# First raw-Bass version of the DLRM tower: table preparation, one-hot and indirect lookups, pairwise interactions and a three-layer MLP over five hand-synchronised engines

A Trainium2 kernel in raw Bass, reviewed for correctness before it was run.

## The reference

~~~python
import numpy as np
import jax
import jax.numpy as jnp
def _softmax(x, axis=-1):
    return jax.nn.softmax(x, axis=axis)
def _gelu(x):
    return jax.nn.gelu(x, approximate=True)
def _silu(x):
    return jax.nn.silu(x)
def _sigmoid(x):
    return jax.nn.sigmoid(x)
def _layernorm(x, axis=-1, eps=1e-05):
    m = jnp.mean(x, axis=axis, keepdims=True)
    v = jnp.var(x, axis=axis, keepdims=True)
    return (x - m) / jnp.sqrt(v + eps)
def _scatter_add(tgt, idx, src, axis=0):
    return tgt.at[idx].add(src)
def _segment_sum(src, seg, n):
    return jax.ops.segment_sum(src, seg, n)
kernel_name = 'mk_dlrm_tower_d1_rec_r8_887ed9'
def setup_inputs(seed: int=0):
    np.random.seed(seed)
    _w = jnp.asarray
    def _rec_inputs():
        import jax
        import jax.numpy as jnp
        _tk = jax.random.key(seed)
        ids = jnp.stack([jax.random.randint(jax.random.fold_in(_tk, 200 + f), (2048,), 0, v, jnp.int32) for f, v in enumerate([1250, 125000, 12500, 1000, 12500, 12500, 12500, 1000, 1250, 1000, 1000, 1000, 12500, 1000, 1250, 1000, 12500, 1000, 12500, 12500, 1250, 1000, 1000, 12500, 1000, 1000])], axis=1)
        tbl_0 = 0.05 * jax.random.normal(jax.random.fold_in(_tk, 500 + 0), (1250, 128), jnp.float32)
        tbl_1 = 0.05 * jax.random.normal(jax.random.fold_in(_tk, 500 + 1), (125000, 128), jnp.float32)
        tbl_2 = 0.05 * jax.random.normal(jax.random.fold_in(_tk, 500 + 2), (12500, 128), jnp.float32)
        tbl_3 = 0.05 * jax.random.normal(jax.random.fold_in(_tk, 500 + 3), (1000, 128), jnp.float32)
        tbl_4 = 0.05 * jax.random.normal(jax.random.fold_in(_tk, 500 + 4), (12500, 128), jnp.float32)
        tbl_5 = 0.05 * jax.random.normal(jax.random.fold_in(_tk, 500 + 5), (12500, 128), jnp.float32)
        tbl_6 = 0.05 * jax.random.normal(jax.random.fold_in(_tk, 500 + 6), (12500, 128), jnp.float32)
        tbl_7 = 0.05 * jax.random.normal(jax.random.fold_in(_tk, 500 + 7), (1000, 128), jnp.float32)
        tbl_8 = 0.05 * jax.random.normal(jax.random.fold_in(_tk, 500 + 8), (1250, 128), jnp.float32)
        tbl_9 = 0.05 * jax.random.normal(jax.random.fold_in(_tk, 500 + 9), (1000, 128), jnp.float32)
        tbl_10 = 0.05 * jax.random.normal(jax.random.fold_in(_tk, 500 + 10), (1000, 128), jnp.float32)
        tbl_11 = 0.05 * jax.random.normal(jax.random.fold_in(_tk, 500 + 11), (1000, 128), jnp.float32)
        tbl_12 = 0.05 * jax.random.normal(jax.random.fold_in(_tk, 500 + 12), (12500, 128), jnp.float32)
        tbl_13 = 0.05 * jax.random.normal(jax.random.fold_in(_tk, 500 + 13), (1000, 128), jnp.float32)
        tbl_14 = 0.05 * jax.random.normal(jax.random.fold_in(_tk, 500 + 14), (1250, 128), jnp.float32)
        tbl_15 = 0.05 * jax.random.normal(jax.random.fold_in(_tk, 500 + 15), (1000, 128), jnp.float32)
        tbl_16 = 0.05 * jax.random.normal(jax.random.fold_in(_tk, 500 + 16), (12500, 128), jnp.float32)
        tbl_17 = 0.05 * jax.random.normal(jax.random.fold_in(_tk, 500 + 17), (1000, 128), jnp.float32)
        tbl_18 = 0.05 * jax.random.normal(jax.random.fold_in(_tk, 500 + 18), (12500, 128), jnp.float32)
        tbl_19 = 0.05 * jax.random.normal(jax.random.fold_in(_tk, 500 + 19), (12500, 128), jnp.float32)
        tbl_20 = 0.05 * jax.random.normal(jax.random.fold_in(_tk, 500 + 20), (1250, 128), jnp.float32)
        tbl_21 = 0.05 * jax.random.normal(jax.random.fold_in(_tk, 500 + 21), (1000, 128), jnp.float32)
        tbl_22 = 0.05 * jax.random.normal(jax.random.fold_in(_tk, 500 + 22), (1000, 128), jnp.float32)
        tbl_23 = 0.05 * jax.random.normal(jax.random.fold_in(_tk, 500 + 23), (12500, 128), jnp.float32)
        tbl_24 = 0.05 * jax.random.normal(jax.random.fold_in(_tk, 500 + 24), (1000, 128), jnp.float32)
        tbl_25 = 0.05 * jax.random.normal(jax.random.fold_in(_tk, 500 + 25), (1000, 128), jnp.float32)
        _rk = jax.random.fold_in(_tk, 7)
        r_dense_features = -0.000520686 + 1.00062 * jax.random.normal(jax.random.fold_in(_rk, 101), (2048, 128), jnp.float32)
        W_top1 = 0.0405887 * jax.random.normal(jax.random.fold_in(_tk, 801), (607, 512), jnp.float32)
        W_top2 = 0.0441942 * jax.random.normal(jax.random.fold_in(_tk, 802), (512, 256), jnp.float32)
        W_top3 = 0.0625 * jax.random.normal(jax.random.fold_in(_tk, 803), (256, 1), jnp.float32)
        b_top1 = jnp.zeros((512,), jnp.float32)
        b_top2 = jnp.zeros((256,), jnp.float32)
        return (r_dense_features, ids, tbl_0, tbl_1, tbl_2, tbl_3, tbl_4, tbl_5, tbl_6, tbl_7, tbl_8, tbl_9, tbl_10, tbl_11, tbl_12, tbl_13, tbl_14, tbl_15, tbl_16, tbl_17, tbl_18, tbl_19, tbl_20, tbl_21, tbl_22, tbl_23, tbl_24, tbl_25, W_top1, b_top1, W_top2, b_top2, W_top3)
    r_dense_features, ids, tbl_0, tbl_1, tbl_2, tbl_3, tbl_4, tbl_5, tbl_6, tbl_7, tbl_8, tbl_9, tbl_10, tbl_11, tbl_12, tbl_13, tbl_14, tbl_15, tbl_16, tbl_17, tbl_18, tbl_19, tbl_20, tbl_21, tbl_22, tbl_23, tbl_24, tbl_25, W_top1, b_top1, W_top2, b_top2, W_top3 = _rec_inputs()
    def _L0_rec_setup():
        import jax, jax.numpy as jnp
        import numpy as np
        NUM_SPARSE = 26
        EMBED_DIM = 128
        BATCH = 2048
        key = jax.random.key(seed)
        k1, k2 = jax.random.split(key)
        dense_features = jax.random.normal(k1, (BATCH, EMBED_DIM), dtype=jnp.float32)
        sparse_features = jax.random.normal(k2, (BATCH, NUM_SPARSE, EMBED_DIM), dtype=jnp.float32)
        return {'dense_features': dense_features, 'sparse_features': sparse_features}
    _L0_rec_all = _L0_rec_setup()
    _L0_rec_in = {k: v for k, v in _L0_rec_all.items() if k in ()}
    del _L0_rec_all
    return {'r_dense_features': r_dense_features, 'ids': ids, 'tbl_0': tbl_0, 'tbl_1': tbl_1, 'tbl_2': tbl_2, 'tbl_3': tbl_3, 'tbl_4': tbl_4, 'tbl_5': tbl_5, 'tbl_6': tbl_6, 'tbl_7': tbl_7, 'tbl_8': tbl_8, 'tbl_9': tbl_9, 'tbl_10': tbl_10, 'tbl_11': tbl_11, 'tbl_12': tbl_12, 'tbl_13': tbl_13, 'tbl_14': tbl_14, 'tbl_15': tbl_15, 'tbl_16': tbl_16, 'tbl_17': tbl_17, 'tbl_18': tbl_18, 'tbl_19': tbl_19, 'tbl_20': tbl_20, 'tbl_21': tbl_21, 'tbl_22': tbl_22, 'tbl_23': tbl_23, 'tbl_24': tbl_24, 'tbl_25': tbl_25, 'W_top1': W_top1, 'b_top1': b_top1, 'W_top2': W_top2, 'b_top2': b_top2, 'W_top3': W_top3}
def reference(r_dense_features, ids, tbl_0, tbl_1, tbl_2, tbl_3, tbl_4, tbl_5, tbl_6, tbl_7, tbl_8, tbl_9, tbl_10, tbl_11, tbl_12, tbl_13, tbl_14, tbl_15, tbl_16, tbl_17, tbl_18, tbl_19, tbl_20, tbl_21, tbl_22, tbl_23, tbl_24, tbl_25, W_top1, b_top1, W_top2, b_top2, W_top3):
    import jax
    import jax.numpy as jnp
    def _L0_rec_ref(dense_features, sparse_features):
        import jax, jax.numpy as jnp
        import numpy as np
        NUM_SPARSE = 26
        EMBED_DIM = 128
        BATCH = 2048
        F = NUM_SPARSE + 1
        combined = jnp.concatenate([dense_features[:, None, :], sparse_features], axis=1)
        interactions = jnp.einsum('bfd,bgd->bfg', combined, combined)
        iu, ju = jnp.triu_indices(F, k=1)
        interactions_flat = interactions[:, iu, ju]
        return jnp.concatenate([dense_features, interactions_flat], axis=1)
    e = jnp.stack([tbl_0[ids[:, 0]], tbl_1[ids[:, 1]], tbl_2[ids[:, 2]], tbl_3[ids[:, 3]], tbl_4[ids[:, 4]], tbl_5[ids[:, 5]], tbl_6[ids[:, 6]], tbl_7[ids[:, 7]], tbl_8[ids[:, 8]], tbl_9[ids[:, 9]], tbl_10[ids[:, 10]], tbl_11[ids[:, 11]], tbl_12[ids[:, 12]], tbl_13[ids[:, 13]], tbl_14[ids[:, 14]], tbl_15[ids[:, 15]], tbl_16[ids[:, 16]], tbl_17[ids[:, 17]], tbl_18[ids[:, 18]], tbl_19[ids[:, 19]], tbl_20[ids[:, 20]], tbl_21[ids[:, 21]], tbl_22[ids[:, 22]], tbl_23[ids[:, 23]], tbl_24[ids[:, 24]], tbl_25[ids[:, 25]]], axis=1)
    z = _L0_rec_ref(r_dense_features, e)
    z = z.reshape(z.shape[0], -1)
    h = jnp.concatenate([z, r_dense_features], axis=1)
    h = jnp.maximum(h @ W_top1 + b_top1, 0.0)
    h = jnp.maximum(h @ W_top2 + b_top2, 0.0)
    y = h @ W_top3
    return y
_drawn_inputs = setup_inputs
def setup_inputs(seed=0):
    import zlib
    import numpy as np
    out = dict(_drawn_inputs(seed))
    spreads = {'b_top1': (0.0, 0.1), 'b_top2': (0.0, 0.1)}
    factors = {}
    for name, (base, spread) in spreads.items():
        noise = np.random.default_rng([zlib.crc32(name.encode()), seed]).standard_normal(out[name].shape)
        drawn = base * np.exp(spread * noise) if base else spread * noise
        out[name] = jnp.asarray(drawn.astype(out[name].dtype))
    for name, factor in factors.items():
        out[name] = (out[name] * factor).astype(out[name].dtype)
    return out
~~~

## The kernel

A first version; none has passed the check yet.

The kernel computes the whole tower in blocks of 256 samples. Eight 1000-row tables stay in SBUF as float32r high and low parts and are looked up by one-hot matmuls, while the other eighteen fields use indirect DMA and PE transposes. Per-sample Gram matrices go through a DRAM scratch that turns them into 351 pair rows, and the MLP uses three-term float32r products. A prologue splits the tables while making block 0's one-hots, and dynamic loops then overlap each block's lookups with the previous block's layers.

~~~python
from contextlib import ExitStack
import concourse.bass as bass
import numpy as np
from concourse import mybir
BATCH, FIELDS, DIM = 2048, 26, 128
FEATURES = FIELDS + 1
SMALL_ROWS = 1000
ONEHOT = [3, 7, 9, 10, 11, 13, 15, 17]
GATHER = [f for f in range(FIELDS) if f not in ONEHOT]
SLOTS = [0] + [1 + f for f in GATHER] + [1 + f for f in ONEHOT]
HALF = 128
BLOCK = 2 * HALF
BLOCKS = BATCH // BLOCK
SHIFTS = FEATURES // 2
PAIR_F = 9
PAIR_CHUNKS = FEATURES // PAIR_F
PAIR_ROWS = PAIR_F * SHIFTS
N1, N2 = 512, 256
def build_tower(nc, dense_t, gather_ids, onehot_ids, tables, small_tables, row_numbers,
                identity, w1_pairs, w1_dense, b1, w2, b2, w3, out):
    f32, f32r, i32 = mybir.dt.float32, mybir.dt.float32r, mybir.dt.int32
    ALU, ACT = mybir.AluOpType, mybir.ActivationFunctionType
    NG, NO = len(GATHER), len(ONEHOT)
    GROUP = 4
    GROUPS = [(s, min(GROUP, NG - s)) for s in range(0, NG, GROUP)]
    NGR = len(GROUPS)
    TCHUNKS = 8
    TPART = SMALL_ROWS // TCHUNKS
    PAIRS = NO // 2
    QUADS, QROWS = 4, 32
    BANK_ROWS = QROWS // 2
    WRAP = FEATURES + SHIFTS
    TB = BLOCK // QUADS
    PITCH = WRAP * TB
    XCHUNKS = PAIR_CHUNKS + 1
    K1, K2 = N1 // 128, N2 // 128
    scratch = nc.dram_tensor("interaction_scratch", (128, PITCH), f32, kind="Internal").ap()
    ctx = ExitStack()
    with ctx:
        def sb(name, shape, dt=f32):
            return ctx.enter_context(nc.sbuf_tensor(name, shape, dt))
        def sem(name):
            return ctx.enter_context(nc.semaphore(name))
        ident = sb("ident", [128, 128])
        rownum = sb("rownum", [TPART, TCHUNKS])
        idx = [sb(f"idx{h}", [128, NG], i32) for h in range(2)]
        oh_ids = sb("oh_ids", [TPART, NO, BLOCK], i32)
        rows = [sb(f"rows{h}", [128, NG, DIM]) for h in range(2)]
        EW = HALF * FEATURES
        emb = [sb(f"emb{h}", [128, EW + 32 - FEATURES]) for h in range(2)]
        stage = [sb(f"stage{s}", [128, 1024]) for s in range(2)]
        tbl = [sb(f"tbl_{p}", [TPART, NO, TCHUNKS, DIM], f32r) for p in ("hi", "lo")]
        onehot = [sb(f"onehot{s}", [TPART, TCHUNKS, BLOCK], f32r) for s in range(2)]
        dense = sb("dense", [128, BLOCK])
        inter = sb("inter", [128, WRAP, TB])
        x = sb("x", [128, XCHUNKS, BLOCK])
        xr = [sb(f"x_{p}", [128, XCHUNKS, BLOCK], f32r) for p in ("hi", "lo")]
        w1r = [sb(f"w1_{p}", [128, XCHUNKS, N1], f32r) for p in ("hi", "lo")]
        w2r = [sb(f"w2_{p}", [128, K1, N2], f32r) for p in ("hi", "lo")]
        w3s = sb("w3s", [128, K2])
        b1s = sb("b1s", [128, K1])
        b2s = sb("b2s", [128, K2])
        h1 = sb("h1", [128, K1, BLOCK])
        h1r = [sb(f"h1_{p}", [128, K1, BLOCK], f32r) for p in ("hi", "lo")]
        h2 = sb("h2", [128, K2, BLOCK])
        ycol = sb("ycol", [128, 2 * BLOCKS])
        yrow = sb("yrow", [2 * BLOCKS, 128])
        def pb(name):
            return ctx.enter_context(nc.psum_tensor(name, [128, 512], f32))
        ps_t = [pb(f"ps_t{b}") for b in range(2)]
        ps_o = [pb(f"ps_o{b}") for b in range(2)]
        ps_g = [pb(f"ps_g{b}") for b in range(2)]
        ps_m = [pb(f"ps_m{b}") for b in range(2)]
        consts_loaded = sem("consts_loaded")
        stage_loaded = [sem(f"stage_loaded{s}") for s in range(2)]
        idx_loaded = [sem(f"idx_loaded{h}") for h in range(2)]
        oh_ids_loaded = sem("oh_ids_loaded")
        dense_loaded = sem("dense_loaded")
        gathered = [[sem(f"gathered{h}_{g}") for g in range(NGR)] for h in range(2)]
        stage_split = sem("stage_split")
        onehot_ready = sem("onehot_ready")
        onehot_used = sem("onehot_used")
        onehot_placed = sem("onehot_placed")
        dense_placed = sem("dense_placed")
        transposed = sem("transposed")
        rows_placed = sem("rows_placed")
        gram_done = sem("gram_done")
        gram_copied = sem("gram_copied")
        inter_stored = sem("inter_stored")
        x_loaded = [sem(f"x_loaded{c}") for c in range(XCHUNKS)]
        staged = sem("staged")
        x_hi = sem("x_hi")
        h1_hi = sem("h1_hi")
        x_split = sem("x_split")
        l1_done = sem("l1_done")
        h1_ready = sem("h1_ready")
        h1_split = sem("h1_split")
        l2_done = sem("l2_done")
        h2_ready = sem("h2_ready")
        l3_done = sem("l3_done")
        y_copied = sem("y_copied")
        y_turned = sem("y_turned")
        y_row = sem("y_row")
        pool_step, sp_step, dve_step = sem("pool_step"), sem("sp_step"), sem("dve_step")
        out_stored = sem("out_stored")
        def wait(eng, s, value):
            if not isinstance(value, int) or value > 0:
                eng.wait_ge(s, value)
        items = [(small_tables[k].rearrange("(p c) d -> p (c d)", c=TCHUNKS), TPART, TCHUNKS * DIM)
                 for k in range(NO)]
        items += [(w1_pairs[:, 0:2, :].rearrange("p c n -> p (c n)"), PAIR_ROWS, 2 * N1),
                  (w1_pairs[:, 2, :], PAIR_ROWS, N1),
                  (w1_dense.rearrange("p c n -> p (c n)"), 128, 2 * N1),
                  (w2.rearrange("p c n -> p (c n)"), 128, K1 * N2)]
        block = ctx.enter_context(nc.Block())
        @block.sync
        def _(sp):
            def load_idx(i, h):
                sp.dma_start(idx[h][:, :], gather_ids[2 * i + h]).then_inc(idx_loaded[h], 16)
            def load_oh_ids(i):
                src = onehot_ids[i]
                sp.dma_start(oh_ids[:, :, :].rearrange("p k b -> p (k b)"),
                             src.to_broadcast([TPART, NO * BLOCK])).then_inc(oh_ids_loaded, 16)
            def load_dense(i):
                sp.dma_start(dense[:, :], dense_t[i]).then_inc(dense_loaded, 16)
            def load_stage(n):
                src, r, w = items[n]
                if n >= 2:
                    sp.wait_ge(stage_split, n - 1)
                sp.dma_start(stage[n % 2][0:r, 0:w], src).then_inc(stage_loaded[n % 2], 16)
            def next_block_loads(i):
                for g, (_, n) in enumerate(GROUPS):
                    sp.wait_ge(gathered[0][g], (i + 1) * 16 * n)
                sp.sem_inc(sp_step, 1)
                load_idx(i + 1, 0)
                sp.wait_ge(onehot_ready, NO * (i + 1))
                sp.sem_inc(sp_step, 1)
                load_oh_ids(i + 1)
                sp.wait_ge(dense_placed, 2 * (i + 1))
                sp.sem_inc(sp_step, 1)
                load_dense(i + 1)
                for g, (_, n) in enumerate(GROUPS):
                    sp.wait_ge(gathered[1][g], (i + 1) * 16 * n)
                sp.sem_inc(sp_step, 1)
                load_idx(i + 1, 1)
            def turn_interactions(i):
                sp.wait_ge(gram_copied, 8 * (i + 1))
                for c in range(PAIR_CHUNKS):
                    wait(sp, x_loaded[c], 16 * QUADS * i)
                sp.dma_start(scratch, inter[:, :, :].rearrange("p g t -> p (g t)")
                             ).then_inc(inter_stored, 16)
                wait(sp, x_split, XCHUNKS * i)
                sp.sem_inc(sp_step, 1)
                sp.dma_start(x[:, PAIR_CHUNKS, :], dense_t[i]).then_inc(x_loaded[PAIR_CHUNKS], 16)
                sp.wait_ge(inter_stored, 16 * (i + 1))
                for c in range(PAIR_CHUNKS):
                    for j in range(QUADS):
                        src = bass.AP(tensor=scratch.tensor,
                                      offset=(QROWS * j + PAIR_F * c) * PITCH + (PAIR_F * c + 1) * TB,
                                      ap=[[PITCH + TB, PAIR_F], [TB, SHIFTS], [1, TB]])
                        sp.dma_start(x[0:PAIR_ROWS, c, TB * j:TB * (j + 1)], src
                                     ).then_inc(x_loaded[c], 16)
            load_idx(0, 0)
            load_idx(0, 1)
            sp.dma_start(rownum[:, :], row_numbers).then_inc(consts_loaded, 16)
            load_oh_ids(0)
            load_stage(0)
            load_stage(1)
            load_dense(0)
            for dst, src in ((ident, identity), (w3s, w3), (b1s, b1), (b2s, b2)):
                sp.dma_start(dst[:, :], src).then_inc(consts_loaded, 16)
            for n in range(2, len(items)):
                load_stage(n)
            next_block_loads(0)
            turn_interactions(0)
            with sp.Fori(1, BLOCKS - 1) as i:
                next_block_loads(i)
                turn_interactions(i)
            turn_interactions(BLOCKS - 1)
            sp.wait_ge(y_row, 1)
            sp.dma_start(out, yrow[:, :]).then_inc(out_stored, 16)
            sp.wait_ge(out_stored, 16)
        @block.gpsimd
        def _(pool):
            def gather_half(i, h):
                pool.wait_ge(idx_loaded[h], 16 * (i + 1))
                for g, (s, n) in enumerate(GROUPS):
                    wait(pool, transposed, 2 * NGR * (i - 1) + NGR * h + g + 1)
                    pool.sem_inc(pool_step, 1)
                    for k in range(s, s + n):
                        pool.indirect_dma_start(
                            rows[h][:, k, :], None, tables[k],
                            bass.IndirectOffsetOnAxis(ap=idx[h][:, k:k + 1], axis=0),
                        ).then_inc(gathered[h][g], 16)
            gather_half(0, 0)
            gather_half(0, 1)
            with pool.Fori(1, BLOCKS) as i:
                gather_half(i, 0)
                gather_half(i, 1)
        @block.tensor
        def _(pe):
            def onehot_lookups(i, pairs):
                for u in pairs:
                    for k in (2 * u, 2 * u + 1):
                        pe.wait_ge(onehot_ready, NO * i + k + 1)
                        if k % 2 == 0:
                            wait(pe, onehot_placed, 2 * (PAIRS * i + u - 1))
                        o = ps_o[u % 2][:, BLOCK * (k % 2):BLOCK * (k % 2 + 1)]
                        for c in range(TCHUNKS):
                            for p in range(2):
                                mm = pe.matmul(o, tbl[p][:, k, c, :], onehot[k % 2][:, c, :],
                                               start=(c + p == 0), stop=(c == TCHUNKS - 1 and p == 1))
                        mm.then_inc(onehot_used, 1)
            def transposes(i, h):
                for g, (s, n) in enumerate(GROUPS):
                    q = NGR * h + g
                    pe.wait_ge(gathered[h][g], 16 * n * (i + 1))
                    wait(pe, rows_placed, 2 * NGR * i + q - 1)
                    for k in range(n):
                        mm = pe.transpose(ps_t[q % 2][:, 128 * k:128 * (k + 1)], rows[h][:, s + k, :],
                                          ident[:, :])
                    mm.then_inc(transposed, 1)
            def grams(i, h):
                pe.wait_ge(rows_placed, 2 * NGR * i + NGR * (h + 1))
                pe.wait_ge(onehot_placed, NO * (i + 1))
                pe.wait_ge(dense_placed, 2 * (i + 1))
                for q in range(2):
                    wait(pe, gram_copied, 2 * (4 * i + 2 * h + q - 1))
                    for u in range(BANK_ROWS):
                        for j in range(QUADS):
                            a = (QROWS * j + BANK_ROWS * q + u) * FEATURES
                            mm = pe.matmul(
                                ps_g[q][QROWS * j:QROWS * (j + 1), FEATURES * u:FEATURES * (u + 1)],
                                emb[h][:, a:a + QROWS], emb[h][:, a:a + FEATURES],
                                start=True, stop=True, tile_position=(0, QROWS * j))
                    mm.then_inc(gram_done, 1)
            def split_products(o, w, v, chunks, n):
                terms = [(c, a, b) for c in chunks for a, b in ((0, 0), (0, 1), (1, 0))]
                for m, (c, a, b) in enumerate(terms):
                    r = PAIR_ROWS if w is w1r and c < PAIR_CHUNKS else 128
                    mm = pe.matmul(o, w[a][0:r, c, 128 * n:128 * (n + 1)], v[b][0:r, c, :],
                                   start=(m == 0), stop=(m == len(terms) - 1))
                return mm
            def layer1(m):
                pe.wait_ge(x_split, XCHUNKS * (m + 1))
                for n in range(K1):
                    if n == 0:
                        wait(pe, h2_ready, K2 * m)
                    if n == 2:
                        wait(pe, y_copied, m)
                    o = ps_m[n // 2][:, BLOCK * (n % 2):BLOCK * (n % 2 + 1)]
                    split_products(o, w1r, xr, range(XCHUNKS), n).then_inc(l1_done, 1)
            def layer2(m):
                pe.wait_ge(h1_split, 2 * (m + 1))
                for n in range(K2):
                    o = ps_m[0][:, BLOCK * n:BLOCK * (n + 1)]
                    split_products(o, w2r, h1r, range(K1), n).then_inc(l2_done, 1)
            def layer3(m):
                pe.wait_ge(h2_ready, K2 * (m + 1))
                for t in range(2):
                    for c in range(K2):
                        mm = pe.matmul(ps_m[1][:, t:t + 1], h2[:, c, 128 * t:128 * (t + 1)],
                                       w3s[:, c:c + 1], start=(c == 0), stop=(c == K2 - 1))
                mm.then_inc(l3_done, 1)
            def front(i, between):
                onehot_lookups(i, range(PAIRS - 1))
                transposes(i, 0)
                onehot_lookups(i, [PAIRS - 1])
                grams(i, 0)
                if between:
                    layer1(i - 1)
                transposes(i, 1)
                if between:
                    layer2(i - 1)
                grams(i, 1)
                if between:
                    layer3(i - 1)
            pe.wait_ge(consts_loaded, 16 * 5)
            pe.wait_ge(stage_split, NO)
            front(0, False)
            pe.wait_ge(stage_split, len(items))
            with pe.Fori(1, BLOCKS) as i:
                front(i, True)
            layer1(BLOCKS - 1)
            layer2(BLOCKS - 1)
            layer3(BLOCKS - 1)
            pe.wait_ge(y_copied, BLOCKS)
            pe.transpose(ps_t[0][0:2 * BLOCKS, 0:128], ycol[:, :], ident[:, :]).then_inc(y_turned, 1)
        @block.scalar
        def _(act):
            def emb_view(h):
                return emb[h][:, 0:EW].rearrange("d (r f) -> d r f", f=FEATURES)
            def place_onehot(i, pairs):
                for u in pairs:
                    if u == 0:
                        wait(act, gram_done, 4 * i)
                    act.wait_ge(onehot_used, NO * i + 2 * u + 2)
                    f = 1 + NG + 2 * u
                    for h in range(2):
                        for k in range(2):
                            src = ps_o[u % 2][:, BLOCK * k:BLOCK * (k + 1)].rearrange(
                                "d (j h t) -> d j h t", h=2, t=QROWS)[:, :, h, :]
                            dst = emb_view(h)[:, :, f + k].rearrange("d (j t) -> d j t", t=QROWS)
                            op = nc.scalar.activation(dst, src, ACT.Copy)
                        op.then_inc(onehot_placed, 1)
            def place_rows(i, h):
                wait(act, gram_done, 4 * (i - 1) + 2 * (h + 1))
                for g, (s, n) in enumerate(GROUPS):
                    q = NGR * h + g
                    act.wait_ge(transposed, 2 * NGR * i + q + 1)
                    src = ps_t[q % 2][:, 0:128 * n].rearrange("d (k r) -> d r k", r=128)
                    nc.scalar.activation(emb_view(h)[:, :, 1 + s:1 + s + n], src, ACT.Copy
                                         ).then_inc(rows_placed, 1)
            def copy_grams(i, h):
                if h == 0:
                    wait(act, inter_stored, 16 * i)
                for q in range(2):
                    act.wait_ge(gram_done, 4 * i + 2 * h + q + 1)
                    src = ps_g[q][:, 0:BANK_ROWS * FEATURES].rearrange("p (t g) -> p g t", g=FEATURES)
                    t = QROWS * h + BANK_ROWS * q
                    nc.scalar.activation(inter[:, 0:FEATURES, t:t + BANK_ROWS], src, ACT.Copy
                                         ).then_inc(gram_copied, 1)
                    nc.scalar.activation(inter[:, FEATURES:WRAP, t:t + BANK_ROWS], src[:, 0:SHIFTS, :],
                                         ACT.Copy).then_inc(gram_copied, 1)
            def relu1(m):
                wait(act, h1_split, 2 * m)
                for n in range(K1):
                    act.wait_ge(l1_done, K1 * m + n + 1)
                    nc.scalar.activation(h1[:, n, :], ps_m[n // 2][:, BLOCK * (n % 2):BLOCK * (n % 2 + 1)],
                                         ACT.Relu, bias=b1s[:, n:n + 1]).then_inc(h1_ready, 1)
            def relu2(m):
                wait(act, l3_done, m)
                for n in range(K2):
                    act.wait_ge(l2_done, K2 * m + n + 1)
                    nc.scalar.activation(h2[:, n, :], ps_m[0][:, BLOCK * n:BLOCK * (n + 1)],
                                         ACT.Relu, bias=b2s[:, n:n + 1]).then_inc(h2_ready, 1)
            def body(i, between):
                place_onehot(i, range(PAIRS - 1))
                place_rows(i, 0)
                place_onehot(i, [PAIRS - 1])
                copy_grams(i, 0)
                if between:
                    relu1(i - 1)
                place_rows(i, 1)
                if between:
                    relu2(i - 1)
                copy_grams(i, 1)
            act.wait_ge(consts_loaded, 16 * 5)
            body(0, False)
            with act.Fori(1, BLOCKS) as i:
                body(i, True)
            relu1(BLOCKS - 1)
            relu2(BLOCKS - 1)
        @block.vector
        def _(dve):
            count = [0]
            def in_order(op):
                op.then_inc(staged, 1)
                count[0] += 1
                dve.wait_ge(staged, count[0])
            def split_stage(n):
                src, r, w = items[n]
                dve.wait_ge(stage_loaded[n % 2], 16 * (n // 2 + 1))
                s = stage[n % 2]
                if n < NO:
                    parts = [t[:, n, :, :].rearrange("p c d -> p (c d)") for t in tbl]
                elif n == NO:
                    parts = [t[0:r, 0:2, :].rearrange("p c n -> p (c n)") for t in w1r]
                elif n == NO + 1:
                    parts = [t[0:r, 2, :] for t in w1r]
                elif n == NO + 2:
                    in_order(nc.vector.tensor_tensor(s[:, 0:N1], s[:, 0:N1], s[:, N1:2 * N1], ALU.add))
                    parts, w = [t[:, PAIR_CHUNKS, :] for t in w1r], N1
                else:
                    parts = [t[:, :, :].rearrange("p c n -> p (c n)") for t in w2r]
                hi, lo = parts
                in_order(nc.vector.tensor_copy(hi, s[0:r, 0:w]))
                nc.vector.tensor_tensor(lo, s[0:r, 0:w], hi.bitcast(f32), ALU.subtract
                                        ).then_inc(stage_split, 1)
            def make_onehot(i, k):
                if k == 0:
                    dve.wait_ge(oh_ids_loaded, 16 * (i + 1))
                wait(dve, onehot_used, NO * i + k - 1)
                for c in range(TCHUNKS):
                    op = nc.vector.tensor_scalar(onehot[k % 2][:, c, :], oh_ids[:, k, :],
                                                 rownum[:, c:c + 1], None, ALU.is_equal)
                op.then_inc(onehot_ready, 1)
            def place_dense(i):
                dve.wait_ge(dense_loaded, 16 * (i + 1))
                wait(dve, gram_done, 4 * i)
                for h in range(2):
                    src = dense[:, :].rearrange("d (j h t) -> d j h t", h=2, t=QROWS)[:, :, h, :]
                    dst = emb[h][:, 0:EW].rearrange("d (j t f) -> d j t f", t=QROWS, f=FEATURES)
                    nc.vector.tensor_copy(dst[:, :, :, 0], src).then_inc(dense_placed, 1)
            def split_x(m):
                wait(dve, l1_done, K1 * m)
                for c in (PAIR_CHUNKS, *range(PAIR_CHUNKS)):
                    r, n = (128, 1) if c == PAIR_CHUNKS else (PAIR_ROWS, QUADS)
                    dve.wait_ge(x_loaded[c], 16 * n * (m + 1))
                    nc.vector.tensor_copy(xr[0][0:r, c, :], x[0:r, c, :]).then_inc(x_hi, 1)
                    dve.wait_ge(x_hi, XCHUNKS * m + (c + 1) % XCHUNKS + 1)
                    nc.vector.tensor_tensor(xr[1][0:r, c, :], x[0:r, c, :],
                                            xr[0][0:r, c, :].bitcast(f32), ALU.subtract
                                            ).then_inc(x_split, 1)
            def split_h1(m):
                wait(dve, l2_done, K2 * m)
                for a in range(2):
                    dve.wait_ge(h1_ready, K1 * m + 2 * a + 2)
                    part = [t[:, 2 * a:2 * a + 2, :].rearrange("p c b -> p (c b)") for t in (h1, *h1r)]
                    nc.vector.tensor_copy(part[1], part[0]).then_inc(h1_hi, 1)
                    dve.wait_ge(h1_hi, 2 * m + a + 1)
                    nc.vector.tensor_tensor(part[2], part[0], part[1].bitcast(f32), ALU.subtract
                                            ).then_inc(h1_split, 1)
            def copy_y(m):
                dve.wait_ge(l3_done, m + 1)
                dve.sem_inc(dve_step, 1)
                nc.vector.tensor_copy(ycol[:, bass.ds(2 * m, 2)], ps_m[1][:, 0:2]
                                      ).then_inc(y_copied, 1)
            dve.wait_ge(consts_loaded, 16 * 5)
            for h in range(2):
                nc.vector.memset(emb[h][:, EW:], 0.0)
            for k in range(NO):
                split_stage(k)
                make_onehot(0, k)
            for n in range(NO, len(items)):
                split_stage(n)
            place_dense(0)
            for k in range(2):
                make_onehot(1, k)
            with dve.Fori(1, BLOCKS - 1) as i:
                for k in range(2, NO):
                    make_onehot(i, k)
                place_dense(i)
                split_x(i - 1)
                split_h1(i - 1)
                for k in range(2):
                    make_onehot(i + 1, k)
                copy_y(i - 1)
            last = BLOCKS - 1
            for k in range(2, NO):
                make_onehot(last, k)
            place_dense(last)
            for m in (last - 1, last):
                split_x(m)
                split_h1(m)
                copy_y(m)
            dve.wait_ge(y_turned, 1)
            nc.vector.tensor_copy(yrow[:, :], ps_t[0][0:2 * BLOCKS, 0:128]).then_inc(y_row, 1)
def kernel(**inputs):
    import concourse.bacc as bacc
    from concourse.bass_utils import run_bass_kernel_spmd
    a = {k: np.asarray(v) for k, v in inputs.items()}
    ids = a["ids"].reshape(BLOCKS, 4, 2, 32, FIELDS)
    gather_ids = ids[..., GATHER].transpose(0, 2, 1, 3, 4).reshape(2 * BLOCKS, HALF, len(GATHER))
    onehot_ids = a["ids"].reshape(BLOCKS, BLOCK, FIELDS)[..., ONEHOT].transpose(0, 2, 1)
    dense_t = a["r_dense_features"].reshape(BLOCKS, BLOCK, DIM).transpose(0, 2, 1)
    w1 = a["W_top1"]
    row_of, n = {}, DIM
    for f in range(FEATURES):
        for g in range(f + 1, FEATURES):
            row_of[f, g] = n
            n += 1
    order = [row_of[tuple(sorted((SLOTS[f], SLOTS[(f + k) % FEATURES])))]
             for f in range(FEATURES) for k in range(1, SHIFTS + 1)]
    w1_pairs = w1[order].reshape(PAIR_CHUNKS, PAIR_ROWS, N1).transpose(1, 0, 2)
    w1_dense = np.stack([w1[:DIM], w1[n:]], axis=1)
    named = {
        "dense_t": dense_t,
        "gather_ids": gather_ids,
        "onehot_ids": onehot_ids.reshape(BLOCKS, 1, len(ONEHOT) * BLOCK),
        "tables": [a[f"tbl_{f}"] for f in GATHER],
        "small_tables": [a[f"tbl_{f}"] for f in ONEHOT],
        "row_numbers": np.arange(SMALL_ROWS, dtype=np.float32).reshape(SMALL_ROWS // 8, 8),
        "identity": np.eye(128, dtype=np.float32),
        "w1_pairs": w1_pairs,
        "w1_dense": w1_dense,
        "b1": a["b_top1"].reshape(N1 // 128, 128).T,
        "w2": a["W_top2"].reshape(N1 // 128, 128, N2).transpose(1, 0, 2),
        "b2": a["b_top2"].reshape(N2 // 128, 128).T,
        "w3": a["W_top3"].reshape(N2 // 128, 128).T,
    }
    nc = bacc.Bacc("TRN2", target_bir_lowering=False, num_devices=1)
    arrays = {}
    def declare(name, array):
        array = np.ascontiguousarray(array)
        arrays[name] = array
        return nc.dram_tensor(name, array.shape, mybir.dt.from_np(array.dtype), kind="ExternalInput").ap()
    args = {}
    for name, v in named.items():
        args[name] = ([declare(f"{name}_{n}", t) for n, t in enumerate(v)] if isinstance(v, list)
                      else declare(name, v))
    args["out"] = nc.dram_tensor("out", (2 * BLOCKS, HALF), mybir.dt.float32, kind="ExternalOutput").ap()
    build_tower(nc, **args)
    result = run_bass_kernel_spmd(nc, [arrays], core_ids=[0])
    return result.results[0]["out"].reshape(BATCH, 1)
~~~

## The check

The check is the build for the chip, then a run in the instruction-level simulator with its race detector on. The run must end, and the outputs must be finite and agree with the reference within bounds. The ways it can end:

A. it passes
B. a data race: two accesses to the same memory (SBUF, PSUM or DRAM) that nothing orders, a PSUM bank conflict among them
C. a semaphore race: a wait that different increments can meet, or an increment or clear that is not ordered with a wait and can change what the wait sees
D. deadlock or hang: instructions wait on each other for ever, whether the build finds the cycle, the simulator stops, or the run times out
E. NaN or inf turns up in an output or on the way
F. wrong values: finite, but they differ from the reference by more than the check allows
G. a read of memory that was never written or still holds another tile's data, or an access out of bounds
H. the build refuses the kernel: no space, an operand or instruction that the hardware rules do not allow, or a check of the builder such as low-precision accumulation
I. the chip stops the program with an error

## The review, before the run

**Space.** The SBUF tensors add up to about 208,200 bytes per partition. The largest are `tbl` at 65,536, `emb` at 27,688, and `rows` at 18,432. The Trainium skill's SBUF page leaves about 208 KiB (212,992 bytes) after the descriptor scratch, so they fit with little to spare. Eight `[128, 512]` f32 PSUM tensors fill exactly eight banks.

**Prologue, engine by engine.** This place deserves the least trust.

DVE runs `for k in range(NO): split_stage(k); make_onehot(0, k)`. `make_onehot` contains `wait(dve, onehot_used, NO * i + k - 1)`. For i = 0 the values are -1 and 0 for k = 0 and 1, and the helper skips both. For k = 2 the value is 1, which is a real wait. It protects `onehot[0]`, which k = 0 filled.

Only PE raises `onehot_used`, in `onehot_lookups`. Before `front(0, False)` PE executes `pe.wait_ge(stage_split, NO)`, which needs 8. Only `split_stage` on DVE raises `stage_split`, once per item.

When DVE reaches `make_onehot(0, 2)`, it has run `split_stage(0)`, `(1)` and `(2)`, so `stage_split` is 3. The splits for k = 3 to 7 stand behind the wait in DVE's program order. DVE needs `onehot_used >= 1`, and PE needs `stage_split >= 8` before it can give that. Two one-hot buffers allow two fields ahead, while PE demands all eight. No other engine raises either semaphore.

The other engines stop behind this pair:
- SP issues `load_stage(4)` at `stage_split >= 3`, then stops in `load_stage(5)`, which needs 4.
- ACT passes `consts_loaded` and stops at `onehot_used >= 2`.
- Pool finishes both gathers of block 0 and stops at `idx_loaded[0] >= 32`.

**Before the stop.**
- `consts_loaded` has five DMAs and is waited on only at 80.
- `stage_loaded` is kept per slot, and a reload waits for `stage_split`, so one load is in flight per semaphore.
- `hi` is ordered before `lo` by `in_order`.
- The `gathered[h][g]` waits take the full 16·n per group.
- The `rownum`, `oh_ids` and `idx` reads are behind full counts. No race or unwritten read appears here.

**Steady state, if the prologue passed.**
- `onehot_placed` gets 2 per pair, 8 per block, matching `NO * (i + 1)`.
- `rows_placed` and `transposed` get 10 per block.
- `gram_done` gets 4 per block and `gram_copied` 8; the waits agree.
- `emb` reuse is behind `gram_done` in `place_onehot`, `place_rows` and `place_dense`. The five tail columns read by the last 32-wide slice are zeroed.
- `scratch` is rewritten only after every `x_loaded[c]` count of the previous block. `x` is rewritten after `x_split`.
- `x_hi` with `(c + 1) % XCHUNKS` matches the order 3, 0, 1, 2.

**A second doubt.** `layer1` increments `l1_done` after n = 0 and goes on to n = 1 in the same bank `ps_m[0]`, while `relu1` may already be reading n = 0's half. `layer2` and `relu2` do the same. The Trainium skill's PSUM page says a collision is by bank and quadrant even at disjoint columns. `place_onehot` avoids this by waiting for both halves; the MLP does not. The run cannot reach it.

**Layout and numerics.** Sample position 64j + 32h + t agrees between `gather_ids`, `place_dense`, `place_onehot` and the `inter` columns. Source row f and column f + 1 + k match `order`. `w1_dense` stacks the two dense slices of W_top1, and `split_stage` adds them. The high/low split drops only the low-by-low product, and a one-hot is exact.

**Build.** The `x` load pairs a `[117, 64]` destination with a `[9, 13, 64]` source, and the waits take register expressions. No line shown settles whether the builder accepts these, so a small chance stays there.

Chances: A 1%, B 4%, C 1%, D 85%, E 0.5%, F 1%, G 1%, H 6%, I 0.5%.
Forecast: D.

## The result

The version deadlocked.

~~~text
DeadlockException: Deadlock detected!
simulate(): machine quiescent with 29 timeline(s) still parked — deadlock:
  core 0 I-1687: parked on SemWait { wait: SyncWait { sync_type: semaphore, id: 119, ant_name: Some("onehot_used"), wait_mode: sem_ge_imm, wait_value: Some(2), wait_reg: None }, receive_overhead_ns: 8 }
  core 0 I-1688: parked on DeviceAcquire { device: Engine { engine: Activation, component: WAIT_STAGE }, role: OTHER, parts: DeviceParts { mask: 65535, mode: 0 } }
  core 0 I-1689: parked on DeviceAcquire { device: Engine { engine: Activation, component: WAIT_STAGE }, role: OTHER, parts: DeviceParts { mask: 65535, mode: 0 } }
  core 0 I-1690: parked on DeviceAcquire { device: Engine { engine: Activation, component: WAIT_STAGE }, role: OTHER, parts: DeviceParts { mask: 65535, mode: 0 } }
  core 0 I-1692: parked on DeviceAcquire { device: Engine { engine: Activation, component: WAIT_STAGE }, role: OTHER, parts: DeviceParts { mask: 65535, mode: 0 } }
  core 0 I-1693: parked on DeviceAcquire { device: Engine { engine: Activation, component: WAIT_STAGE }, role: OTHER, parts: DeviceParts { mask: 65535, mode: 0 } }
  core 0 I-1694: parked on DeviceAcquire { device: Engine { engine: Activation, component: WAIT_STAGE }, role: OTHER, parts: DeviceParts { mask: 65535, mode: 0 } }
  core 0 I-1695: parked on DeviceAcquire { device: Engine { engine: Activation, component: WAIT_STAGE }, role: OTHER, parts: DeviceParts { mask: 65535, mode: 0 } }
  core 0 I-1697: parked on DeviceAcquire { device: Engine { engine: Activation, component: WAIT_STAGE }, role: OTHER, parts: DeviceParts { mask: 65535, mode: 0 } }
  core 0 I-1702: parked on DeviceAcquire { device: Engine { engine: Activation, component: ISSUE_QUEUE }, role: OTHER, parts: DeviceParts { mask: 65535, mode: 0 } }
  core 0 I-1926: parked on SemWait { wait: SyncWait { sync_type: semaphore, id: 119, ant_name: Some("onehot_used"), wait_mode: sem_ge_imm, wait_value: Some(1), wait_reg: None }, receive_overhead_ns: 7 }
  core 0 I-1927: parked on DeviceAcquire { device: Engine { engine: DVE, component: WAIT_STAGE }, role: OTHER, parts: DeviceParts { mask: 65535, mode: 0 } }
  core 0 I-1928: parked on DeviceAcquire { device: Engine { engine: DVE, component: WAIT_STAGE }, role: OTHER, parts: DeviceParts { mask: 65535, mode: 0 } }
  core 0 I-1929: parked on DeviceAcquire { device: Engine { engine: DVE, component: WAIT_STAGE }, role: OTHER, parts: DeviceParts { mask: 65535, mode: 0 } }
  core 0 I-1930: parked on DeviceAcquire 
~~~

## The repair

A later version passed the same check. Against the failing version:

~~~diff
--- before.py
+++ after.py
@@ -129,8 +129,7 @@
                     sp.wait_ge(stage_split, n - 1)
                 sp.dma_start(stage[n % 2][0:r, 0:w], src).then_inc(stage_loaded[n % 2], 16)
             def next_block_loads(i):
-                for g, (_, n) in enumerate(GROUPS):
-                    sp.wait_ge(gathered[0][g], (i + 1) * 16 * n)
+                sp.wait_ge(transposed, 2 * NGR * i + NGR)
                 sp.sem_inc(sp_step, 1)
                 load_idx(i + 1, 0)
                 sp.wait_ge(onehot_ready, NO * (i + 1))
@@ -139,18 +138,15 @@
                 sp.wait_ge(dense_placed, 2 * (i + 1))
                 sp.sem_inc(sp_step, 1)
                 load_dense(i + 1)
-                for g, (_, n) in enumerate(GROUPS):
-                    sp.wait_ge(gathered[1][g], (i + 1) * 16 * n)
+                sp.wait_ge(transposed, 2 * NGR * i + 2 * NGR)
                 sp.sem_inc(sp_step, 1)
                 load_idx(i + 1, 1)
             def turn_interactions(i):
                 sp.wait_ge(gram_copied, 8 * (i + 1))
-                for c in range(PAIR_CHUNKS):
-                    wait(sp, x_loaded[c], 16 * QUADS * i)
+                sp.sem_inc(sp_step, 1)
+                wait(sp, x_split, XCHUNKS * i)
                 sp.dma_start(scratch, inter[:, :, :].rearrange("p g t -> p (g t)")
                              ).then_inc(inter_stored, 16)
-                wait(sp, x_split, XCHUNKS * i)
-                sp.sem_inc(sp_step, 1)
                 sp.dma_start(x[:, PAIR_CHUNKS, :], dense_t[i]).then_inc(x_loaded[PAIR_CHUNKS], 16)
                 sp.wait_ge(inter_stored, 16 * (i + 1))
                 for c in range(PAIR_CHUNKS):
@@ -202,6 +198,8 @@
             def onehot_lookups(i, pairs):
                 for u in pairs:
                     for k in (2 * u, 2 * u + 1):
+                        if isinstance(i, int):
+                            pe.wait_ge(stage_split, k + 1)
                         pe.wait_ge(onehot_ready, NO * i + k + 1)
                         if k % 2 == 0:
                             wait(pe, onehot_placed, 2 * (PAIRS * i + u - 1))
@@ -276,7 +274,6 @@
                 if between:
                     layer3(i - 1)
             pe.wait_ge(consts_loaded, 16 * 5)
-            pe.wait_ge(stage_split, NO)
             front(0, False)
             pe.wait_ge(stage_split, len(items))
             with pe.Fori(1, BLOCKS) as i:
@@ -325,13 +322,14 @@
             def relu1(m):
                 wait(act, h1_split, 2 * m)
                 for n in range(K1):
-                    act.wait_ge(l1_done, K1 * m + n + 1)
+                    if n % 2 == 0:
+                        act.wait_ge(l1_done, K1 * m + n + 2)
                     nc.scalar.activation(h1[:, n, :], ps_m[n // 2][:, BLOCK * (n % 2):BLOCK * (n % 2 + 1)],
                                          ACT.Relu, bias=b1s[:, n:n + 1]).then_inc(h1_ready, 1)
             def relu2(m):
                 wait(act, l3_done, m)
+                act.wait_ge(l2_done, K2 * (m + 1))
                 for n in range(K2):
-                    act.wait_ge(l2_done, K2 * m + n + 1)
                     nc.scalar.activation(h2[:, n, :], ps_m[0][:, BLOCK * n:BLOCK * (n + 1)],
                                          ACT.Relu, bias=b2s[:, n:n + 1]).then_inc(h2_ready, 1)
             def body(i, between):
~~~

## Which parts matter

Each of these was run through the same check:

- the repair without its part at lines 132 to 133 (from `for g, (_, n) in enumerate(GROUPS):`) of the failing version: passed the check
- the repair without its part at lines 142 to 143 (from `for g, (_, n) in enumerate(GROUPS):`) of the failing version: passed the check
- the repair without its part at lines 148 to 153 (from `for c in range(PAIR_CHUNKS):`) of the failing version: passed the check
- the repair without its part at lines 205 to 205 (from `pe.wait_ge(onehot_ready, NO * i + k + 1)`) of the failing version: passed the check
- only the part of the repair at lines 279 to 279 (from `pe.wait_ge(stage_split, NO)`) of the failing version: failed with a data race ("PsumBankConflict: PSUM bank conflict (core 0): Activation READ(ps_m0) and the earlier PE WRITE(ps_m0) both use PSUM bank 6, partitions 0-31, and nothing orders them: the earlier instruction is PE instruction #718 and engine Activation is only synchronized with PE instructions through #706. Two engines may not access one 2048-byte PSUM bank within the same 32-partition quadrant at the same time, reads included and whether or not their bytes overlap (here partitions 0-127 on PE and 0-127 on Activation): the bank is one single-ported RAM per partition and t")
- the repair without its part at lines 328 to 334 (from `act.wait_ge(l1_done, K1 * m + n + 1)`) of the failing version: failed with a data race ("PsumBankConflict: PSUM bank conflict (core 0): Activation READ(ps_m0) and the earlier PE WRITE(ps_m0) both use PSUM bank 6, partitions 0-31, and nothing orders them: the earlier instruction is PE instruction #718 and engine Activation is only synchronized with PE instructions through #706. Two engines may not access one 2048-byte PSUM bank within the same 32-partition quadrant at the same time, reads included and whether or not their bytes overlap (here partitions 0-127 on PE and 0-127 on Activation): the bank is one single-ported RAM per partition and t")

## Why

**The cycle.** Two engines stop in the prologue, each before the increment the other needs.

DVE runs `for k in range(NO):` with `split_stage(k)` and then `make_onehot(0, k)`. Inside `make_onehot` stands `wait(dve, onehot_used, NO * i + k - 1)`. At i = 0 this gives -1, 0 and 1 for k = 0, 1 and 2. The helper skips values that are not positive, so the first real wait is `onehot_used >= 1` at k = 2. By then three items are split and `stage_split` is 3. The splits of fields 3 to 7 come later in DVE's code.

PE executes `pe.wait_ge(stage_split, NO)`, which needs 8, before `front(0, False)`. The first `mm.then_inc(onehot_used, 1)` is inside `front`, so it comes after that wait. No other engine raises either semaphore. DVE needs 1 from PE, and PE needs five more splits from DVE.

**The message.** I-1926 is a DVE wait for `onehot_used` with value 1. `make_onehot` yields 1 only at i = 0, k = 2. I-1687 is an Activation wait for value 2, which is `NO * i + 2 * u + 2` at i = 0, u = 0. It is a bystander. The other Activation and DVE lines queue behind these two. The printed text breaks off before any PE entry, so PE's wait is read from the code.

**The cure.** Deleting `pe.wait_ge(stage_split, NO)` removes the cycle. PE then multiplies field 0 as soon as `onehot_ready` is 1, raises `onehot_used`, and DVE goes on. The run with only this deletion ended in a PSUM bank conflict instead of a deadlock, so the one line accounts for the hang.

This is no mere silencing. The split of table k still precedes its one-hots in DVE's order, and PE waits for `onehot_ready`. The added `pe.wait_ge(stage_split, k + 1)` states that order outright for block 0. The repair without it passed, so the check does not need it.

**A second fault behind the first.** That same run reports an Activation read and a PE write of `ps_m0`, both in bank 6, that nothing orders. Counting PE matmuls and transposes:
- block 0 has 128 + 36 + 256 = 420;
- trip i = 1 adds 96 + 18 + 32 + 128 = 274 before `layer1(0)`, giving 694;
- each n of `layer1` has 12, so n = 0 ends at #706 and n = 1 at #718.

These are the two numbers in the message. `relu1` waited for n = 0 only, and nothing ordered its read with the writes of n = 1 to the other half of the same bank. The part at lines 328 to 334 makes Activation wait for both halves. The repair without it failed with this conflict, so it is needed to pass, though it has nothing to do with the deadlock. It changes `relu2` as well, and no run separates the two. The code has the same pattern there.

**Not involved.** The repair passed without each of the parts at lines 132 to 133, 142 to 143 and 148 to 153. These move SP's waits from `gathered` and `x_loaded` to `transposed` and `x_split`. Each was left out alone. The smallest passing repair may be the deletion plus the relu part, but that combination was not run.

## On a chip

It would hang a chip too: each engine follows its own program order, and neither semaphore has another source, so the waits can never be met. This rests on the code and on the Trainium skill's page "Debugging Trainium Hangs", which lists an unsatisfiable set of semaphore waits as a cause of kernel hangs.

## The review in hindsight

The review was right, and forecast D at 85%. The deciding step was to put numbers into `wait(dve, onehot_used, NO * i + k - 1)` for the first trip and see that k = 2 is the first real wait. It then counted `stage_split` at that point as 3 against the 8 that PE asks for. "Two one-hot buffers allow two fields ahead, while PE demands all eight" is the whole deadlock in one sentence.

Its bystander also matches: it put Activation at `onehot_used >= 2`, which is I-1687. It named `layer1` against `relu1` in `ps_m[0]` as a second doubt and said the run could not reach it. The run with the deletion alone then failed on that conflict. Its claim that `layer2` and `relu2` do the same follows from the code but was not run separately. The small chance it kept for the build did not come about, since the version reached the simulator. No real flaw shows.

## What to carry to other kernels

When a producer fills a ring of N buffers in a prologue, write down its first wait for a free buffer and count what it has signalled by then. If nothing else raises that signal, a consumer that asks for more than that count before freeing its first buffer closes a cycle, so its waits should go per item.

After a deadlock is cured, check the code behind it as if it had never run: here a PSUM bank shared by two output halves, with a reader released after the first half, was the next failure.
